# A change to a kernel

A Trainium2 kernel in raw Bass. Each change is traced through the code before it is run; then its result is given, and at the end why.

## The inputs

From the reference program:

~~~python
kernel_name = 'mk_prb_d1_jaxref_r8_5b982f'
~~~

The reference program's inputs, by name, type and shape:

~~~text
L0_attn_x: float32 [2, 512, 512]
L0_attn_wq_w: float32 [512, 512]
L0_attn_wq_b: float32 [512]
L0_attn_wk_w: float32 [16, 512]
L0_attn_wk_b: float32 [16]
L0_attn_wv_w: float32 [16, 512]
L0_attn_wv_b: float32 [16]
L0_attn_wo_w: float32 [512, 512]
L0_attn_wo_b: float32 [512]
L0_ffn_w_gate: float32 [8, 170, 64]
L0_ffn_w_up: float32 [8, 170, 64]
L0_ffn_w_down: float32 [8, 64, 170]
~~~

## The kernel

This version passes the check below. Parts that the changes do not touch are left out, as marked.

~~~python
import numpy as np
import concourse.bass as bass
from concourse import mybir
from contextlib import ExitStack
FP32 = mybir.dt.float32
BF16 = mybir.dt.bfloat16
FP16 = mybir.dt.float16
ALU = mybir.AluOpType
ACT = mybir.ActivationFunctionType
AX = mybir.AxisListType
P = 128
B, T, D = 2, 512, 512
TOK = B * T
NT = TOK // P
TT = T // P
DC = D // P
H, HD = 32, 16
VW = 2 * HD
J, OD, HID = 8, D // 8, 170
F = J * HID
MF = -(-F // P)
FL = F - (MF - 1) * P
GH = 4
NG = B * H // GH
GB = NG // B
GW = GH * T
NB = T // 32
PAIRS = [(0, 0), (0, 1), (0, 2), (1, 0), (1, 1), (2, 0)]
BANDS = len(PAIRS) * HD
ROWS = BANDS + 2
KV = BANDS + HD
QSLOTS = 2
Q_BANK = 2
TAIL = 5
SLOTS = 4
BLOCKS = [(kc, t) for kc in range(TT) for t in range(kc, TT)]
NBLK = len(BLOCKS)
WIDTH = [(TT - kc) * P for kc in range(TT)]
START = [GH * sum(WIDTH[:kc]) for kc in range(TT)]
PW = GH * sum(WIDTH)
DIAG = [s for s, (kc, t) in enumerate(BLOCKS) if kc == t]
QB = 32
NQ = T // QB
VISITS = [[(6, 0, 0), (0, 0, 14 * QB), (5, 1, 0), (1, 1, 12 * QB)], [(4, 0, 0), (2, 0, 10 * QB)], [(7, 0, 0), (3, 1, 0)]]
NV = len(VISITS)
VISIT_AT = {0: 0, 3: 1, 6: 2}
DOWN_BANK = 7
EARLY = 2
MDT_AT = {6: (0, 3), 7: (3, 6), 8: (6, 9), 9: (9, MF)}
ROWS_AT = {10 + 2 * (NV * g + v): (g, v) for g in range(EARLY) for v in range(NV)}
MAXIMA_EARLY = {17: 0}
BY_ACT = (2, 3)
BUILT = [0, DC, 2 * DC - len(BY_ACT), 3 * DC - 2 * len(BY_ACT)]
EXPANDED_AT = {2: (0, 0), 3: (0, 1), 4: (1, 0), 5: (1, 1)}
DOWN_EVEN = [{4: (0, 1), 5: (1, 2), 6: (2, 3), 8: (3, 4), 9: (4, 5)},
             {1: (5, 6), 2: (6, 7), 4: (7, 8), 5: (8, 9), 6: (9, 10), 7: (10, MF)}]
DOWN_ODD = [{0: (0, 1), 1: (1, 2), 2: (2, 3), 4: (3, 4), 5: (4, 5), 6: (5, 6), 8: (6, 7), 9: (7, 8)},
            {0: (8, 9), 1: (9, 10), 2: (10, MF)}]
DOWN_STEPS = 3 * NT // 2
DOWN_ADDED = {3 * j + a: (2 * j + b - 1, n) for j in range(NT // 2) for a, b, n in ((1, 1, 2), (3, 2, 0))}
MAXIMA_AT = 3
SUMS_AT = 3
SUMS_BANK = 6
OUT_BANK = 7
OUT_AT = {k: [(s, k - DOWN_STEPS, c) for c, s in enumerate((4, 6, 8)) if k - DOWN_STEPS < TT]
             + [(1, k - DOWN_STEPS - 1, DC - 1) for _ in range(k > DOWN_STEPS)] for k in range(DOWN_STEPS, NG + 1)}
LATE_AT = {NG - 2: [(4, 4, 0), (5, 4, 1), (6, 5, 0), (7, 5, 1), (8, 6, 0), (9, 6, 1)],
           NG - 1: [(0, 7, 0), (2, 7, 1)],
           NG: [(0, 4, 2), (2, 5, 2), (4, 6, 2), (5, 7, 2)]}
TILE_SETS = (slice(0, 2), slice(2, TT), slice(TT, NT))
LOADED = [0, 1, 2, 3, 4, 4, 5, 5]
KEEP_WARM = 5
EPS = 1e-5
WARM_UPS = 19
XS = 1024.0
HS = 0.125
MASKED = -1e30
def build(nc, x, wqT, wkvT, woT, bq, bkv, bo, wg, wu, wd, signs, bands, out):
    ctx = ExitStack()
    with ctx:
        def sb(name, shape, dt=FP32):
            return ctx.enter_context(nc.sbuf_tensor(name, shape, dt))
        def sem(name):
            return ctx.enter_context(nc.semaphore(name))
# ... lines 85 to 100 left out
        signs_sb = sb("signs_sb", [P, 2, DC, J])
        bands_sb = sb("bands_sb", [BANDS, 2])
        raw = sb("raw", [P, max(3 * F, SLOTS * GW // 2)])
        qstack = raw[0:ROWS, 0:SLOTS * GW // 2].bitcast(BF16)
        mgu = sb("mgu", [P, 2, DC, F], FP16)
        mg, mu = mgu[:, 0], mgu[:, 1]
# ... lines 107 to 115 left out
        kvf = early[0:KV, 2 * D:2 * D + TOK]
        kfirst = early[0:BANDS, TT * D:TT * D + TOK // 2].bitcast(BF16)
        krest = early[0:BANDS, TT * D + TOK // 2:TT * D + TOK // 2 + TOK]
        kcast = early[0:BANDS, TT * D + 3 * TOK // 2:TT * D + 2 * TOK].bitcast(BF16)
        kstack = sb("kstack", [ROWS, TOK], BF16)
        v_sb = sb("v_sb", [P, NT, VW])
# ... lines 122 to 141 left out
        identb = sb("identb", [P, P], BF16)
        pick = sb("pick", [P, QB], BF16)
        maskq = sb("maskq", [P, 2 * QB], BF16)
        negm = sb("negm", [P, 2, NQ])
        mparts = sb("mparts", [P, 2, 2, NQ], BF16)
        mrows = sb("mrows", [2 * NQ, 2, P], BF16)
        rden = sb("rden", [P, 2, NB])
        ps = ctx.enter_context(nc.psum_tensor("ps", [P, 8, 512], FP32))
        q_dram = nc.dram_tensor("q_parts", [3, D, TOK], BF16, kind="Internal").ap()
        m_dram = nc.dram_tensor("minus_maxima", [NG, GH, 2, T], BF16, kind="Internal").ap()
# ... lines 152 to 175 left out
        mrow_ld = [sem("mrow_ld0"), sem("mrow_ld1")]
        rows_ready, rows_used, m1_ready, mparts_ready = sem("rows_ready"), sem("rows_used"), sem("m1_ready"), sem("mparts_ready")
        mt_ready, mt_read, cols_ready, exp_ready = sem("mt_ready"), sem("mt_read"), sem("cols_ready"), sem("exp_ready")
        sel_ready, pv_ready, turned_ready, rden_ready, mean_ready, attnT_ready = (
# ... lines 180 to 183 left out
        def _(sp):
            x_t = x.rearrange("(n p) d -> p n d", p=P)
            def load_x(i):
                tiles = slice(LOADED.index(i), LOADED.index(i) + LOADED.count(i))
                sp.dma_start(x_sb[:, tiles, :], x_t[:, tiles, :]).then_inc(x_ld[i], 16)
            def load_raw(i, w):
                sp.dma_start(raw[:, i * F:(i + 1) * F], w).then_inc(raw_ld[i], 16)
            def store_high(u):
                b, m = u // DC, u % DC
                sp.wait_ge(q1_ready, u + 1)
                sp.dma_start(q_dram[0, m * P:(m + 1) * P, b * T:(b + 1) * T], qhigh[:, u, :]).then_inc(q_out[u], 16)
            def store_low(u):
                b, m = u // DC, u % DC
                sp.wait_ge(q2_ready, u + 1)
                sp.wait_ge(q3_ready, u + 1)
                sp.dma_start(q_dram[1:3, m * P:(m + 1) * P, b * T:(b + 1) * T].rearrange("r p t -> p r t"),
                             qlow[:, u % QSLOTS]).then_inc(q_out[u], 16)
# ... lines 201 to 213 left out
            def load_stack(g):
                sp.wait_ge(q_out[g // 2], 32)
                for r, (part, _) in enumerate(PAIRS):
                    sp.dma_start(
                        qstack[r * HD:(r + 1) * HD, (g % SLOTS) * GW:(g % SLOTS + 1) * GW].rearrange("d (h t) -> d h t", h=GH),
                        q_dram[part, (g % GB) * GH * HD:(g % GB + 1) * GH * HD, (g // GB) * T:(g // GB + 1) * T]
                        .rearrange("(h d) t -> d h t", d=HD)).then_inc(stack_ld[g % 2], 16)
            def load_maxima(g):
                sp.wait_ge(mt_read, g + 1)
                sp.dma_start(m_dram[g].rearrange("h r (s q) -> (r s) h q", q=QB),
                             mrows[:, g % 2, :].rearrange("s (h q) -> s h q", h=GH)).then_inc(mrow_st[g % 2], 16)
                sp.wait_ge(mrow_st[g % 2], 16 * (g // 2 + 1))
                sp.dma_start(qstack[BANDS:ROWS, (g % SLOTS) * GW:(g % SLOTS + 1) * GW].rearrange("r (h x) -> r h x", h=GH),
                             m_dram[g].rearrange("h r x -> r h x")).then_inc(mrow_ld[g % 2], 16)
            out_t = out.rearrange("(n p) d -> p n d", p=P)
            def store(t):
                sp.wait_ge(y_ready, t + 1)
                sp.dma_start(out_t[:, t, :], x_sb[:, t, :]).then_inc(y_out, 16)
# ... lines 232 to 238 left out
            store_low(2)
            sp.wait_ge(stack_ld[0], 16 * len(PAIRS))
            load_stack(2)
            store_low(3)
            sp.wait_ge(stack_ld[1], 16 * len(PAIRS))
            load_stack(3)
            for u in range(4, B * DC):
                store_low(u)
            load_maxima(0)
            for k in range(NG + 1):
                if SLOTS <= k + 3 < NG:
                    sp.wait_ge(cols_ready, NBLK * k)
                    load_stack(k + 3)
                if k + 1 < NG:
# ... lines 253 to 259 left out
        def _(pool):
# ... lines 261 to 265 left out
            pool.wait_ge(filled, 8)
            nc.gpsimd.memset(kstack[BANDS:ROWS, :], 1.0).then_inc(filled, 1)
            pool.wait_ge(filled, 9)
            for m in (identf, ident16, identb):
                nc.gpsimd.affine_select(out=m[:], in_=m[:], compare_op=ALU.not_equal, fill=1.0, base=0,
                                        pattern=[[-1, P]], channel_multiplier=1).then_inc(consts, 1)
            nc.gpsimd.affine_select(out=pick[:], in_=pick[:], compare_op=ALU.not_equal, fill=1.0, base=0,
                                    pattern=[[-1, QB]], channel_multiplier=1).then_inc(consts, 1)
            nc.gpsimd.affine_select(out=maskq[0:QB, :], in_=maskq[0:QB, :], compare_op=ALU.is_ge, fill=MASKED, base=0,
                                    pattern=[[-1, 2 * QB]], channel_multiplier=1).then_inc(consts, 1)
            def rsqrt(t):
                pool.wait_ge(vare_ready, t.stop)
                nc.gpsimd.tensor_tensor(rstd[:, t], vare[:, t], half[:, t], ALU.pow).then_inc(rstd_ready, t.stop - t.start)
            def q_third(u):
                pool.wait_ge(qr_ready, u + 1)
                pool.wait_ge(q2_ready, u + 1)
                nc.gpsimd.tensor_tensor(qlow[:, u % QSLOTS, 1, :], qrest[u], qlow[:, u % QSLOTS, 0, :],
                                        ALU.subtract).then_inc(q3_ready, 1)
            for t in TILE_SETS:
                rsqrt(t)
            pool.wait_ge(bo_ld, 16)
            def hidden_low(m, b, rows):
                n = 2 * m + b
                pool.wait_ge(hid_ready, n + 1)
                pool.wait_ge(hhi_ready, n + 1)
                cols = slice(b * T, (b + 1) * T)
                nc.gpsimd.tensor_tensor(hbuf[0:rows, 1, m, cols], hid[0:rows, b, :],
                                        hbuf[0:rows, 0, m, cols], ALU.subtract).then_inc(hlo_ready, 1)
            pool.wait_ge(xn_ready, NT)
            for m in range(MF):
# ... lines 296 to 304 left out
            def zero_above(g, s):
                kc = BLOCKS[s][0]
                corner = (probs[g % 2][:, START[kc]:START[kc] + GH * WIDTH[kc]]
                          .rearrange("p (h w) -> p h w", h=GH)[:, :, 0:P])
                pool.wait_ge(exp_ready, NBLK * g + s + 1)
                nc.gpsimd.affine_select(out=corner, in_=corner, compare_op=ALU.is_ge, fill=0.0, base=0,
                                        pattern=[[0, GH], [1, P]], channel_multiplier=-1).then_inc(sel_ready, 1)
            def divide(g):
                pool.wait_ge(rden_ready, g + 1)
                if g >= 4:
                    pool.wait_ge(attnT_ready, g // 2 - 1)
                src = turned[:, g % 2, :].rearrange("p (n r) -> p n r", n=NB)[:, :, 0:HD]
                dst = means[:, g // 2 % 2, :].rearrange("p (n r) -> p n r", n=NB)[:, :, g % 2 * HD:(g % 2 + 1) * HD]
                nc.gpsimd.tensor_tensor(dst, src, rden[:, g % 2, :].unsqueeze(2).to_broadcast([P, NB, HD]),
                                        ALU.mult).then_inc(mean_ready, 1)
# ... lines 320 to 329 left out
        def _(act):
# ... lines 331 to 337 left out
            def q_first(u):
                act.wait_ge(q_ready, u + 1)
                nc.scalar.activation(qhigh[:, u, :], ps[:, Q_BANK + u % DC, :], ACT.Identity,
                                     bias=bq_sb[:, u % DC:u % DC + 1]).then_inc(q1_ready, 1)
            def q_second(u):
                act.wait_ge(qr_ready, u + 1)
                if u >= QSLOTS:
                    act.wait_ge(q_out[u - QSLOTS], 32)
                nc.scalar.activation(qlow[:, u % QSLOTS, 0, :], qrest[u], ACT.Copy).then_inc(q2_ready, 1)
            def kv_full(b):
                act.wait_ge(k_ready, b + 1)
                nc.scalar.activation(kvf[:, b * T:(b + 1) * T], ps[0:KV, 6 + b, :], ACT.Identity,
                                     bias=bkv_sb[:, 0:1]).then_inc(kf_ready, 1)
            def k_first():
                act.wait_ge(kf_ready, B)
                nc.scalar.activation(kfirst, kvf[0:BANDS], ACT.Copy).then_inc(k1_ready, 1)
            def k_cast():
                act.wait_ge(kr_ready, 1)
                nc.scalar.activation(kcast, krest, ACT.Copy).then_inc(kc_ready, 1)
            def turned_x(n):
                act.wait_ge(xt_ready, n + 1)
                src = ps[:, n % 2, :].rearrange("p (c q) -> p c q", c=DC)
                nc.scalar.activation(xnT[:, :, n * P:(n + 1) * P], src, ACT.Copy).then_inc(xnT_ready, 1)
            def x_high(b):
                t = slice(b * T, (b + 1) * T)
                act.wait_ge(xnT_ready, (b + 1) * TT)
                for c in range(DC):
                    nc.scalar.activation(xhi[:, c, t], xnT[:, c, t], ACT.Copy, scale=XS).then_inc(xhi_ready, 1)
            def down_sum():
                act.wait_ge(raw_ld[2], 16)
                nc.scalar.activation(md[:, 0, :], raw[:, 2 * F:3 * F], ACT.Abs, accum_out=wsum[:, 2:3]).then_inc(wsum_act, 1)
            def expand(c, kind, dst, ks):
                for k in ks:
                    j = (2 * c) ^ k
                    last = nc.scalar.activation(dst[:, c, k * HID:(k + 1) * HID], tern[:, j * HID:(j + 1) * HID], ACT.Copy,
                                                scale=signs_sb[:, kind, c, k:k + 1])
                if ks[-1] == J - 1:
                    last.then_inc(built_act, 1)
            def expand_down(n):
                if n in EXPANDED_AT:
                    c, part = EXPANDED_AT[n]
                    act.wait_ge(tern_done, 3)
                    expand(BY_ACT[c], 1, md, range(part * J // 2, (part + 1) * J // 2))
# ... lines 381 to 397 left out
            for b in range(B):
                kv_full(b)
            def sigmoid(m, b, rows):
                n = 2 * m + b
                act.wait_ge(gate_ready, n + 1)
                nc.scalar.activation(sig[0:rows, b, :], ps[0:rows, 2 * b, :], ACT.Sigmoid,
                                     scale=gscale[0:rows, 0:1]).then_inc(sig_ready, 1)
            def hidden_high(m, b, rows):
                n = 2 * m + b
                cols = slice(b * T, (b + 1) * T)
                act.wait_ge(hid_ready, n + 1)
                nc.scalar.activation(hbuf[0:rows, 0, m, cols], hid[0:rows, b, :],
                                     ACT.Copy).then_inc(hhi_ready, 1)
# ... lines 411 to 419 left out
            def copy_down(m):
                rows = P if m < MF - 1 else FL
                act.wait_ge(mdt_ready, m + 1)
                nc.scalar.activation(mdT[0:rows, m, :], ps[0:rows, 4 + m % 4, 0:D // 2].bitcast(FP16),
                                     ACT.Copy).then_inc(mdT_ready[0], 1)
# ... lines 425 to 440 left out
            def exponent(g, s):
                kc, t = BLOCKS[s]
                dst = (probs[g % 2][:, START[kc]:START[kc] + GH * WIDTH[kc]]
                       .rearrange("p (h w) -> p h w", h=GH)[:, :, (t - kc) * P:(t - kc + 1) * P])
                act.wait_ge(cols_ready, NBLK * g + s + 1)
                if s == 0 and g >= 2:
                    act.wait_ge(pv_ready, g - 1)
                nc.scalar.activation(dst, ps[:, 4 + s % 2, :].rearrange("p (h q) -> p h q", h=GH), ACT.Exp,
                                     scale=float(HD) ** -0.5).then_inc(exp_ready, 1)
            act.wait_ge(built, BUILT[3])
            act.wait_ge(up_ready, 2 * MF)
# ... lines 452 to 455 left out
        def _(dve):
            def statistics(t):
                for n in range(t.start, t.stop):
                    dve.wait_ge(x_ld[LOADED[n]], 16)
                    nc.vector.bn_stats(stats[:, n, :], x_sb[:, n, :]).then_inc(stats_done, 1)
                for n in range(t.start, t.stop):
                    dve.wait_ge(stats_done, n + 1)
                    nc.vector.bn_aggr(mv[:, n, :], stats[:, n, :]).then_inc(mv_done, 1)
                dve.wait_ge(mv_done, t.stop)
                nc.vector.tensor_scalar(vare[:, t], mv[:, t, 1], EPS, None, ALU.add).then_inc(vare_ready, t.stop - t.start)
            def normalise(t):
                dve.wait_ge(rstd_ready, t.stop)
                for n in range(t.start, t.stop):
                    if n >= TT:
                        dve.wait_ge(xt_ready, n - TT + 1)
                    nc.vector.tensor_scalar(xn[:, n % TT, :], x_sb[:, n, :], mv[:, n, 0:1], rstd[:, n:n + 1],
                                            ALU.subtract, ALU.mult).then_inc(xn_ready, 1)
            def x_low(b):
                dve.wait_ge(xnT_ready, (b + 1) * TT)
                dve.wait_ge(xhi_ready, (b + 1) * DC)
                t = slice(b * T, (b + 1) * T)
                for c in range(DC):
                    last = nc.vector.scalar_tensor_tensor(out=xlo[:, c, t], in0=xnT[:, c, t], scalar=XS,
                                                          in1=xhi[:, c, t], op0=ALU.mult, op1=ALU.subtract)
                last.then_inc(xlo_ready, 1)
            def q_rest(u):
                dve.wait_ge(q1_ready, u + 1)
                nc.vector.scalar_tensor_tensor(out=qrest[u], in0=ps[:, Q_BANK + u % DC, :], scalar=bq_sb[:, u % DC:u % DC + 1],
                                               in1=qhigh[:, u, :], op0=ALU.add, op1=ALU.subtract).then_inc(qr_ready, 1)
            def k_rest():
                dve.wait_ge(k1_ready, 1)
                nc.vector.scalar_tensor_tensor(out=krest, in0=kfirst, scalar=bands_sb[:, 0:1], in1=kvf[0:BANDS],
                                               op0=ALU.mult, op1=ALU.add).then_inc(kr_ready, 1)
            def k_stack():
                dve.wait_ge(kc_ready, 1)
                nc.vector.scalar_tensor_tensor(out=kstack[0:BANDS, :], in0=kcast, scalar=bands_sb[:, 1:2], in1=krest,
                                               op0=ALU.mult, op1=ALU.add).then_inc(kstack_ready, 1)
            def v_copy(b):
                dve.wait_ge(v_ready, b + 1)
                nc.vector.tensor_copy(v_sb[:, b * TT:(b + 1) * TT, 0:HD],
                                      ps[:, 4, b * TT * HD:(b + 1) * TT * HD].rearrange("p (t d) -> p t d", t=TT)).then_inc(vsb_ready, 1)
            def negatives(w):
                if w:
                    dve.wait_ge(built, BUILT[w])
                if w == 2:
                    dve.wait_ge(built_act, len(BY_ACT))
                nc.vector.tensor_scalar(neg[:], raw[:, w * F:(w + 1) * F], nthr[:, w:w + 1], None,
                                        ALU.is_lt).then_inc(neg_done, 1)
            def ternary(w):
                dve.wait_ge(neg_done, w + 1)
                nc.vector.scalar_tensor_tensor(out=tern[:], in0=raw[:, w * F:(w + 1) * F], scalar=thr[:, w:w + 1], in1=neg[:],
                                               op0=ALU.is_gt, op1=ALU.subtract).then_inc(tern_done, 1)
                dve.wait_ge(tern_done, w + 1)
            def expand(c, kind, dst, ks=range(J)):
                for k in ks:
                    j = (2 * c) ^ k
                    last = nc.vector.tensor_scalar(dst[:, c, k * HID:(k + 1) * HID], tern[:, j * HID:(j + 1) * HID],
                                                   signs_sb[:, kind, c, k:k + 1], None, ALU.mult)
                if ks[-1] == J - 1:
                    last.then_inc(built, 1)
            nc.vector.memset(zeros, 0.0).then_inc(zeros_ready, 1)
            statistics(TILE_SETS[0])
# ... lines 518 to 520 left out
            def raw_sum(w):
                dve.wait_ge(raw_ld[w], 16)
                nc.vector.tensor_reduce(wsum[:, w:w + 1], raw[:, w * F:(w + 1) * F], axis=AX.X, op=ALU.add,
                                        apply_absolute_value=True).then_inc(wsum_ready, 1)
            def thresholds(w, bank, col):
                nc.vector.tensor_scalar(nthr[:, w], ps[:, bank, col], -0.5 / (2 * F * OD), None, ALU.mult).then_inc(thr_ready, 1)
                nc.vector.tensor_scalar(thr[:, w], ps[:, bank, col], 0.5 / (2 * F * OD), None, ALU.mult).then_inc(thr_ready, 1)
            def scales():
                nc.vector.tensor_scalar(gscale[:], thr[:, 0:1], 2.0 / XS, None, ALU.mult).then_inc(schain, 1)
                nc.vector.tensor_scalar(fprod[:], thr[:, 0:1], thr[:, 1:2], 8.0 / HS, ALU.mult, ALU.mult).then_inc(schain, 1)
                dve.wait_ge(schain, 2)
                nc.vector.tensor_scalar(fscale[:], fprod[:], thr[:, 2:3], None, ALU.mult).then_inc(scales_ready, 1)
# ... lines 533 to 564 left out
            q_rest(7)
            def hidden(m, b, rows, first=False):
                n = 2 * m + b
                dve.wait_ge(sig_ready, n + 1)
                nc.vector.scalar_tensor_tensor(out=gated[0:rows, b, :], in0=ps[0:rows, 2 * b, :], scalar=HS / (XS * XS),
                                               in1=sig[0:rows, b, :], op0=ALU.mult, op1=ALU.mult).then_inc(gated_ready, 1)
                dve.wait_ge(gated_ready, n + 1)
                dve.wait_ge(up_ready, n + 1)
                if not first:
                    dve.wait_ge(hlo_ready, n - 1)
                nc.vector.tensor_tensor(hid[0:rows, b, :], ps[0:rows, 2 * b + 1, :], gated[0:rows, b, :],
                                        ALU.mult).then_inc(hid_ready, 1)
            hidden(0, 0, P, first=True)
            k_rest()
            negatives(2)
            hidden(0, 1, P, first=True)
            ternary(2)
            def copy_down(m):
                dve.wait_ge(mdt_ready, m + 1)
                nc.vector.tensor_copy(mdT[:, m, :], ps[:, 4 + m % 4, 0:D // 2].bitcast(FP16)).then_inc(mdT_ready[1], 1)
            def add_down(tile):
                dve.wait_ge(down_ready, tile + 1)
                row = x_sb[:, tile, :]
                nc.vector.scalar_tensor_tensor(out=row, in0=ps[:, DOWN_BANK, :], scalar=fscale[:, 0:1], in1=row,
                                               op0=ALU.mult, op1=ALU.add).then_inc(down_used, 1)
            def add_output(t):
                dve.wait_ge(o_ready, t + 1)
                bank = OUT_BANK if t < TT else t - TT
                nc.vector.tensor_tensor(x_sb[:, t, :], ps[:, bank, :], x_sb[:, t, :], ALU.add).then_inc(y_ready, 1)
            def maxima(g, v):
                dve.wait_ge(rows_ready, NV * g + v + 1)
                for a, pair, col in VISITS[v]:
                    bank, keys = 4 * (g < EARLY) + 2 * pair, 2 * QB * (a + 1)
                    last = nc.vector.tensor_reduce(negm[:, g % 2, 2 * a:2 * a + 2], ps[:, bank:bank + 2, col:col + keys],
                                                   axis=AX.X, op=ALU.max, negate=True)
                last.then_inc(rows_used, 1)
            def split_maxima(g):
                dve.wait_ge(rows_used, NV * (g + 1))
                if g >= 2:
                    dve.wait_ge(mt_ready, g - 1)
                flat = negm[:, g % 2]
                nc.vector.tensor_copy(mparts[:, g % 2, 0, :], flat).then_inc(m1_ready, 1)
                dve.wait_ge(m1_ready, g + 1)
                nc.vector.tensor_tensor(mparts[:, g % 2, 1, :], flat, mparts[:, g % 2, 0, :],
                                        ALU.subtract).then_inc(mparts_ready, 1)
            def copy_maxima(g):
                dve.wait_ge(mt_ready, g + 1)
                if g >= 2:
                    dve.wait_ge(mrow_st[g % 2], 16 * (g // 2))
                nc.vector.tensor_copy(mrows[:, g % 2, :], ps[0:2 * NQ, 4 * (g + 1 < EARLY) + 3, 0:P // 2].bitcast(BF16)).then_inc(mt_read, 1)
            def turn_sums(g):
                dve.wait_ge(pv_ready, g + 1)
                if g >= 2:
                    dve.wait_ge(mean_ready, g - 1)
                nc.vector.transpose(turned[:, g % 2, :], ps[:, SUMS_BANK, :]).then_inc(turned_ready, 1)
                dve.wait_ge(turned_ready, g + 1)
                nc.vector.reciprocal(rden[:, g % 2, :],
                                     turned[:, g % 2, :].rearrange("p (n r) -> p n r", n=NB)[:, :, HD]).then_inc(rden_ready, 1)
            def turn_means(u):
                dve.wait_ge(mean_ready, 2 * u + 2)
                nc.vector.transpose(attnT[:, u % DC, u // DC * T:(u // DC + 1) * T], means[:, u % 2, :]).then_inc(attnT_ready, 1)
            for m in range(1, MF):
                for b in range(B):
                    hidden(m, b, P if m < MF - 1 else FL)
                    if B * m + b == 2:
                        for a in range(B):
                            v_copy(a)
                    if B * m + b == 3:
                        k_stack()
                    if B * m + b in EXPANDED_AT:
                        c, part = EXPANDED_AT[B * m + b]
                        expand(c, 1, md, range(part * J // 2, (part + 1) * J // 2))
                    for a in range(*MDT_AT.get(B * m + b, (0, 0))):
                        if a % 2:
                            copy_down(a)
                    if B * m + b in ROWS_AT:
                        g, n = ROWS_AT[B * m + b]
                        maxima(g, n)
                        if n == NV - 1:
                            split_maxima(g)
                    if B * m + b in MAXIMA_EARLY:
                        copy_maxima(MAXIMA_EARLY[B * m + b])
            dve.wait_ge(xb_ready, NT)
            dve.wait_ge(q_ready, B * DC)
            dve.wait_ge(k_ready, B)
            dve.wait_ge(xhi_ready, B * DC)
            for k in range(NG + 1):
                for v in range(NV):
                    if v == 1 and k + 1 < NG:
                        copy_maxima(k + 1)
                    if k + EARLY < NG:
                        maxima(k + EARLY, v)
                    if v == 2 and k + EARLY < NG:
                        split_maxima(k + EARLY)
                    if k in DOWN_ADDED and DOWN_ADDED[k][1] == v:
                        add_down(DOWN_ADDED[k][0])
                    if v == 0 and k > DOWN_STEPS:
                        add_output(k - DOWN_STEPS - 1)
                    if v == 1 and k:
                        turn_sums(k - 1)
                if k and k % 2 == 0:
                    turn_means(k // 2 - 1)
            for t in range(TT, NT):
                add_output(t)
        @block.tensor
        def _(pe):
            pe.wait_ge(zeros_ready, 1)
            for _ in range(WARM_UPS):
                nc.tensor.matmul(ps[:, 7, :], zeros[:, 0:P], zeros, start=True, stop=True)
            pe.wait_ge(consts, 5)
            def transposes(n):
                pe.wait_ge(xn_ready, n + 1)
                if n >= 2:
                    pe.wait_ge(xnT_ready, n - 1)
                for c in range(DC):
                    last = nc.tensor.transpose(ps[:, n % 2, c * P:(c + 1) * P], xn[:, n % TT, c * P:(c + 1) * P], identf[:])
                last.then_inc(xt_ready, 1)
            def project_q(u):
                b, m = u // DC, u % DC
                if b:
                    pe.wait_ge(q1_ready, m + 1)
                    pe.wait_ge(qr_ready, m + 1)
                for c in range(DC):
                    last = nc.tensor.matmul(ps[:, Q_BANK + m, :], wq_sb[:, c, m * P:(m + 1) * P], xnT[:, c, b * T:(b + 1) * T],
                                            start=c == 0, stop=c == DC - 1)
                last.then_inc(q_ready, 1)
            def project_kv(b):
                for c in range(DC):
                    last = nc.tensor.matmul(ps[0:KV, 6 + b, :], wkv_sb[:, c, :], xnT[:, c, b * T:(b + 1) * T],
                                            start=c == 0, stop=c == DC - 1)
                last.then_inc(k_ready, 1)
            def transpose_v(b):
                for i in range(TT):
                    at = b * TT + i
                    last = nc.tensor.transpose(ps[:, 4, at * HD:(at + 1) * HD], kvf[BANDS:KV, at * P:(at + 1) * P],
                                               identf[BANDS:KV, BANDS:KV])
                last.then_inc(v_ready, 1)
            def keep_warm():
                for _ in range(KEEP_WARM):
                    nc.tensor.matmul(ps[:, 7, :], zeros[:, 0:P], zeros, start=True, stop=True)
            for n in range(TT):
                transposes(n)
# ... lines 707 to 712 left out
            pe.wait_ge(wsum_ready, 2)
            nc.tensor.matmul(ps[:, 7, 0:2], ones[:], wsum[:, 0:2], start=True, stop=True).then_inc(total_ready, 1)
            project_q(2)
            for n in range(TT, NT):
# ... lines 717 to 720 left out
            pe.wait_ge(wsum_act, 1)
            nc.tensor.matmul(ps[:, 0, 0:1], ones[:], wsum[:, 2:3], start=True, stop=True).then_inc(total_ready, 1)
            for u in range(5, B * DC):
                project_q(u)
            pe.wait_ge(wkv_ld, 16)
            pe.wait_ge(thr_ready, 2)
            for b in range(B):
                project_kv(b)
            def hidden(m, b, rows, first=False):
                n = 2 * m + b
                t = slice(b * T, (b + 1) * T)
                if first:
                    pe.wait_ge(xlo_ready, b + 1)
                    if b:
                        pe.wait_ge(q1_ready, DC + 2)
                        pe.wait_ge(qr_ready, DC + 2)
                    else:
                        pe.wait_ge(thr_ready, 4)
                else:
                    pe.wait_ge(hid_ready, n - 1)
                for w, bank, ready in ((mg, 2 * b, gate_ready), (mu, 2 * b + 1, up_ready)):
                    if first:
                        pe.wait_ge(built, BUILT[bank % 2 + 1])
                        if bank % 2:
                            pe.wait_ge(built_act, len(BY_ACT))
                    for c in range(DC):
                        for h, xh in enumerate((xhi, xlo)):
                            last = nc.tensor.matmul(ps[0:rows, bank, :], w[:, c, m * P:m * P + rows], xh[:, c, t],
                                                    start=c == 0 and h == 0, stop=c == DC - 1 and h == 1)
                    last.then_inc(ready, 1)
            def transpose_down(m):
                rows = P if m < MF - 1 else FL
                if m == 0:
                    pe.wait_ge(built, BUILT[3])
                    pe.wait_ge(built_act, 2 * len(BY_ACT))
                    pe.wait_ge(q1_ready, B * DC)
                    pe.wait_ge(qr_ready, B * DC)
                    pe.wait_ge(kf_ready, B)
                    pe.wait_ge(vsb_ready, B)
                if m >= 4:
                    pe.wait_ge(mdT_ready[m % 2], (m - 4) // 2 + 1)
                for c in range(DC):
                    last = nc.tensor.transpose(ps[0:rows, 4 + m % 4, c * P // 2:(c + 1) * P // 2].bitcast(FP16),
                                               md[:, c, m * P:m * P + rows], ident16[:])
                last.then_inc(mdt_ready, 1)
            def down(tile, first, end):
                if first == 0 and tile:
                    pe.wait_ge(down_used, tile)
                elif first == 0:
                    pe.wait_ge(rows_used, NV * EARLY)
                    pe.wait_ge(hlo_ready, 2 * MF)
                    pe.wait_ge(hhi_ready, 2 * MF)
                for m in range(first, end):
                    rows = P if m < MF - 1 else FL
                    for h in range(2):
                        last = nc.tensor.matmul(ps[:, DOWN_BANK, :], hbuf[0:rows, h, m, tile * P:(tile + 1) * P], mdT[0:rows, m, :],
                                                start=m == 0 and h == 0, stop=m == MF - 1 and h == 1, skip_group_check=True)
                if end == MF:
                    last.then_inc(down_ready, 1)
            def scores_by_row(g, v):
                if g == 0 and v == 0:
                    pe.wait_ge(kstack_ready, 1)
                    pe.wait_ge(mdT_ready[0], -(-MF // 2))
                    pe.wait_ge(mdT_ready[1], MF // 2)
                if g == EARLY and v == 0:
                    pe.wait_ge(hid_ready, 2 * MF)
                if v == 0:
                    pe.wait_ge(stack_ld[g % 2], 16 * len(PAIRS) * (g // 2 + 1))
                if g or v:
                    pe.wait_ge(rows_used, NV * g + v)
                if g and v == NV - 1:
                    pe.wait_ge(mt_read, g)
                base = 4 * (g < EARLY)
                for a, pair, col in VISITS[v]:
                    end = col + 2 * QB * (a + 1)
                    for odd in range(2):
                        for h in range(GH):
                            nc.tensor.matmul(ps[h * QB:(h + 1) * QB, base + 2 * pair + odd, end - (2 - odd) * QB:end], pick[:],
                                             maskq[:, 0:(2 - odd) * QB], start=col == 0, stop=False, skip_group_check=True)
                for a, pair, col in VISITS[v]:
                    for odd in range(2):
                        keys = QB * (2 * a + odd + 1)
                        for h in range(GH):
                            at_q = (g % SLOTS) * GW + h * T + keys - QB
                            last = nc.tensor.matmul(ps[h * QB:(h + 1) * QB, base + 2 * pair + odd, col:col + keys], qstack[0:BANDS, at_q:at_q + QB],
                                                    kstack[0:BANDS, (g // GB) * T:(g // GB) * T + keys],
                                                    start=False, stop=True, skip_group_check=True)
                last.then_inc(rows_ready, 1)
            def turn_maxima(g):
                pe.wait_ge(mparts_ready, g + 1)
                pe.wait_ge(rows_used, min(NV * (g + 1) + 1, NV * NG))
                if g:
                    pe.wait_ge(mt_read, g)
                nc.tensor.transpose(ps[0:2 * NQ, 4 * (g + 1 < EARLY) + 3, 0:P // 2].bitcast(BF16),
                                    mparts[:, g % 2].rearrange("p a s -> p (a s)"), identb[:]).then_inc(mt_ready, 1)
            def scores_by_column(g, s):
                kc, t = BLOCKS[s]
                if g == 0 and s == 0:
                    pe.wait_ge(rows_used, NV * EARLY)
                if s == 0:
                    pe.wait_ge(mrow_ld[g % 2], 16 * (g // 2 + 1))
                if g or s >= 2:
                    pe.wait_ge(exp_ready, NBLK * g + s - 1)
                at_k = (g // GB) * T + kc * P
                qs = qstack[:, (g % SLOTS) * GW:(g % SLOTS + 1) * GW].rearrange("r (h q) -> r h q", h=GH)
                nc.tensor.matmul(ps[:, 4 + s % 2, :].rearrange("p (h q) -> p h q", h=GH), kstack[:, at_k:at_k + P],
                                 qs[:, :, t * P:(t + 1) * P], start=True, stop=True).then_inc(cols_ready, 1)
            def weighted_sums(g):
                pe.wait_ge(exp_ready, NBLK * (g + 1))
                pe.wait_ge(sel_ready, len(DIAG) * (g + 1))
                if g:
                    pe.wait_ge(turned_ready, g)
                for kc in range(TT):
                    for h in range(GH):
                        at = START[kc] + h * WIDTH[kc]
                        last = nc.tensor.matmul(ps[h * VW:(h + 1) * VW, SUMS_BANK, kc * P:T], v_sb[:, g // GB * TT + kc, :],
                                                probs[g % 2][:, at:at + WIDTH[kc]], start=kc == 0, stop=kc == TT - 1,
                                                skip_group_check=True)
                last.then_inc(pv_ready, 1)
            def project_out(t, c):
                bank = OUT_BANK if t < TT else t - TT
                if c == 0:
                    pe.wait_ge(wo_ld, 16)
                    if t == 0:
                        pe.wait_ge(down_used, NT)
                    elif t < TT:
                        pe.wait_ge(y_ready, t)
                    elif t == TT:
                        pe.wait_ge(rows_used, NV * NG)
                        pe.wait_ge(mt_read, NG)
                pe.wait_ge(attnT_ready, t // TT * DC + c + 1)
                last = nc.tensor.matmul(ps[:, bank, :], attnT[:, c, t * P:(t + 1) * P], wo_sb[:, c, :],
                                        start=c == 0, stop=c == DC - 1, skip_group_check=True)
                if c == DC - 1:
                    last.then_inc(o_ready, 1)
            for b in range(B):
                hidden(0, b, P, first=True)
            pe.wait_ge(kf_ready, B)
            pe.wait_ge(q1_ready, DC + 3)
            pe.wait_ge(qr_ready, DC + 3)
            for b in range(B):
                transpose_v(b)
            for m in range(1, MF):
                for b in range(B):
                    hidden(m, b, P if m < MF - 1 else FL)
                    for a in range(*MDT_AT.get(B * m + b, (0, 0))):
                        transpose_down(a)
                    if B * m + b in ROWS_AT:
                        scores_by_row(*ROWS_AT[B * m + b])
                    if B * m + b in MAXIMA_EARLY:
                        turn_maxima(MAXIMA_EARLY[B * m + b])
            for k in range(NG + 1):
                for s in range(NBLK):
                    if k < NG:
                        scores_by_column(k, s)
                    if k + 1 < NG and s == MAXIMA_AT:
                        turn_maxima(k + 1)
                    if k + EARLY < NG and s in VISIT_AT:
                        scores_by_row(k + EARLY, VISIT_AT[s])
                    if k and s == SUMS_AT:
                        weighted_sums(k - 1)
                    j, phase = k // 3, k % 3
                    if j < NT // 2 and phase < 2 and s in DOWN_EVEN[phase]:
                        down(2 * j, *DOWN_EVEN[phase][s])
                    if j < NT // 2 and phase == 2 and s in DOWN_ODD[0]:
                        down(2 * j + 1, *DOWN_ODD[0][s])
                    if 0 < j <= NT // 2 and phase == 0 and s in DOWN_ODD[1]:
                        down(2 * j - 1, *DOWN_ODD[1][s])
                    for at, t, c in OUT_AT.get(k, []) + LATE_AT.get(k, []):
                        if at == s:
                            project_out(t, c)
            for t in range(TT, NT):
                project_out(t, DC - 1)
def octonion_signs():
    s = np.zeros((J, J, J), np.float32)
    s[0, 0, 0] = 1.0
    for i in range(1, J):
        s[0, i, i] = s[i, 0, i] = 1.0
        s[i, i, 0] = -1.0
    for a, b, c in [(1, 2, 3), (1, 4, 5), (1, 7, 6), (2, 4, 6), (2, 5, 7), (3, 4, 7), (3, 6, 5)]:
        for p, q, r in ((a, b, c), (b, c, a), (c, a, b)):
            s[p, q, r], s[q, p, r] = 1.0, -1.0
    return s
def slots(w, component_last):
    w = w.transpose(0, 2, 1) if component_last else w
    halves = [w[[j ^ h for j in range(J)]].transpose(1, 0, 2).reshape(OD, F) for h in range(2)]
    return np.ascontiguousarray(np.concatenate(halves, 0))
def kernel(**inputs):
# ... lines 909 to 913 left out
    for c in range(DC):
        for h in range(2):
            for k in range(J):
                rows = slice(h * OD, (h + 1) * OD)
                i = 2 * c + h
                signs[rows, 0, c, k] = s[i ^ k, i, k]
                signs[rows, 1, c, k] = s[i ^ k, k, i]
    bands = np.zeros((BANDS, 2), np.float32)
    for r, (_, part) in enumerate(PAIRS):
        bands[r * HD:(r + 1) * HD, 0:part] = -1.0
    arrays = {
        "x": a["attn_x"].reshape(TOK, D),
        "wqT": a["attn_wq_w"].T,
        "wkvT": np.concatenate([a["attn_wk_w"].T] * len(PAIRS) + [a["attn_wv_w"].T], 1),
        "woT": a["attn_wo_w"].T.reshape(DC, 2, GH, HD, D).transpose(0, 2, 1, 3, 4).reshape(D, D),
        "bq": a["attn_wq_b"].reshape(DC, P).T,
        "bkv": np.concatenate([a["attn_wk_b"]] * len(PAIRS) + [a["attn_wv_b"]]).reshape(KV, 1),
        "bo": a["attn_wo_b"],
        "wg": slots(a["ffn_w_gate"], True),
# ... lines 933 to 939 left out
    args = [nc.dram_tensor(k, v.shape, mybir.dt.from_np(v.dtype), kind="ExternalInput").ap() for k, v in arrays.items()]
    out = nc.dram_tensor("out", (TOK, D), FP32, kind="ExternalOutput").ap()
# ... lines 942 to 945 left out
~~~

## The check

Each version is built for the chip and then run in the instruction-level simulator with its race detector on. The run must end, and the outputs must be finite and agree with the reference within bounds. A version can fail by a data race, a semaphore race, a deadlock, NaN or inf, wrong values, a read of memory that it has not written, or a refusal by the build. The simulator fills memory that was never written with NaN and refuses most reads of bytes that still belong to an earlier tile.

## Change 1, to the kernel above

~~~diff
--- before.py
+++ after.py
@@ -41,13 +41,16 @@
 DIAG = [s for s, (kc, t) in enumerate(BLOCKS) if kc == t]
 QB = 32
 NQ = T // QB
-VISITS = [[(6, 0, 0), (0, 0, 14 * QB), (5, 1, 0), (1, 1, 12 * QB)], [(4, 0, 0), (2, 0, 10 * QB)], [(7, 0, 0), (3, 1, 0)]]
-NV = len(VISITS)
+UNITS = [(0, ((3, 0), (2, 8 * QB))), (0, ((4, 0), (1, 10 * QB))), (2, ((6, 0), (0, 14 * QB))), (0, ((7, 0),)), (2, ((5, 0),))]
+NU = len(UNITS)
+FREE = [-1, 1, 0, 2, 3]
+VISITS = [(0,), (1, 2), (3, 4)]
+TURN_BANK, TURN_COL = 1, T - P // 2
 VISIT_AT = {0: 0, 3: 1, 6: 2}
 DOWN_BANK = 7
 EARLY = 2
 MDT_AT = {6: (0, 3), 7: (3, 6), 8: (6, 9), 9: (9, MF)}
-ROWS_AT = {10 + 2 * (NV * g + v): (g, v) for g in range(EARLY) for v in range(NV)}
+ROWS_AT = {10 + 2 * (len(VISITS) * g + v): (g, v) for g in range(EARLY) for v in range(len(VISITS))}
 MAXIMA_EARLY = {17: 0}
 BY_ACT = (2, 3)
 BUILT = [0, DC, 2 * DC - len(BY_ACT), 3 * DC - 2 * len(BY_ACT)]
@@ -591,15 +594,17 @@
                 dve.wait_ge(o_ready, t + 1)
                 bank = OUT_BANK if t < TT else t - TT
                 nc.vector.tensor_tensor(x_sb[:, t, :], ps[:, bank, :], x_sb[:, t, :], ALU.add).then_inc(y_ready, 1)
-            def maxima(g, v):
-                dve.wait_ge(rows_ready, NV * g + v + 1)
-                for a, pair, col in VISITS[v]:
-                    bank, keys = 4 * (g < EARLY) + 2 * pair, 2 * QB * (a + 1)
+            def maxima(g, n):
+                dve.wait_ge(rows_ready, NU * g + n + 1)
+                first, blocks = UNITS[n]
+                bank = 4 * (g < EARLY) + first
+                for a, col in blocks:
+                    keys = 2 * QB * (a + 1)
                     last = nc.vector.tensor_reduce(negm[:, g % 2, 2 * a:2 * a + 2], ps[:, bank:bank + 2, col:col + keys],
                                                    axis=AX.X, op=ALU.max, negate=True)
                 last.then_inc(rows_used, 1)
             def split_maxima(g):
-                dve.wait_ge(rows_used, NV * (g + 1))
+                dve.wait_ge(rows_used, NU * (g + 1))
                 if g >= 2:
                     dve.wait_ge(mt_ready, g - 1)
                 flat = negm[:, g % 2]
@@ -611,7 +616,7 @@
                 dve.wait_ge(mt_ready, g + 1)
                 if g >= 2:
                     dve.wait_ge(mrow_st[g % 2], 16 * (g // 2))
-                nc.vector.tensor_copy(mrows[:, g % 2, :], ps[0:2 * NQ, 4 * (g + 1 < EARLY) + 3, 0:P // 2].bitcast(BF16)).then_inc(mt_read, 1)
+                nc.vector.tensor_copy(mrows[:, g % 2, :], ps[0:2 * NQ, 4 * (g + 1 < EARLY) + TURN_BANK, TURN_COL:T].bitcast(BF16)).then_inc(mt_read, 1)
             def turn_sums(g):
                 dve.wait_ge(pv_ready, g + 1)
                 if g >= 2:
@@ -638,9 +643,10 @@
                         if a % 2:
                             copy_down(a)
                     if B * m + b in ROWS_AT:
-                        g, n = ROWS_AT[B * m + b]
-                        maxima(g, n)
-                        if n == NV - 1:
+                        g, v = ROWS_AT[B * m + b]
+                        for n in VISITS[v]:
+                            maxima(g, n)
+                        if v == len(VISITS) - 1:
                             split_maxima(g)
                     if B * m + b in MAXIMA_EARLY:
                         copy_maxima(MAXIMA_EARLY[B * m + b])
@@ -649,19 +655,27 @@
             dve.wait_ge(k_ready, B)
             dve.wait_ge(xhi_ready, B * DC)
             for k in range(NG + 1):
-                for v in range(NV):
-                    if v == 1 and k + 1 < NG:
-                        copy_maxima(k + 1)
-                    if k + EARLY < NG:
-                        maxima(k + EARLY, v)
-                    if v == 2 and k + EARLY < NG:
-                        split_maxima(k + EARLY)
-                    if k in DOWN_ADDED and DOWN_ADDED[k][1] == v:
-                        add_down(DOWN_ADDED[k][0])
-                    if v == 0 and k > DOWN_STEPS:
-                        add_output(k - DOWN_STEPS - 1)
-                    if v == 1 and k:
-                        turn_sums(k - 1)
+                rows, down_added = k + EARLY < NG, DOWN_ADDED.get(k)
+                if rows:
+                    maxima(k + EARLY, 0)
+                if down_added and down_added[1] == 0:
+                    add_down(down_added[0])
+                if k > DOWN_STEPS:
+                    add_output(k - DOWN_STEPS - 1)
+                if k + 1 < NG:
+                    copy_maxima(k + 1)
+                if rows:
+                    maxima(k + EARLY, 1)
+                    maxima(k + EARLY, 2)
+                if k:
+                    turn_sums(k - 1)
+                if rows:
+                    maxima(k + EARLY, 3)
+                    maxima(k + EARLY, 4)
+                if down_added and down_added[1]:
+                    add_down(down_added[0])
+                if rows:
+                    split_maxima(k + EARLY)
                 if k and k % 2 == 0:
                     turn_means(k // 2 - 1)
             for t in range(TT, NT):
@@ -767,7 +781,7 @@
                 if first == 0 and tile:
                     pe.wait_ge(down_used, tile)
                 elif first == 0:
-                    pe.wait_ge(rows_used, NV * EARLY)
+                    pe.wait_ge(rows_used, NU * EARLY)
                     pe.wait_ge(hlo_ready, 2 * MF)
                     pe.wait_ge(hhi_ready, 2 * MF)
                 for m in range(first, end):
@@ -777,46 +791,47 @@
                                                 start=m == 0 and h == 0, stop=m == MF - 1 and h == 1, skip_group_check=True)
                 if end == MF:
                     last.then_inc(down_ready, 1)
-            def scores_by_row(g, v):
-                if g == 0 and v == 0:
+            def scores_by_row(g, n):
+                if g == 0 and n == 0:
                     pe.wait_ge(kstack_ready, 1)
                     pe.wait_ge(mdT_ready[0], -(-MF // 2))
                     pe.wait_ge(mdT_ready[1], MF // 2)
-                if g == EARLY and v == 0:
+                if g == EARLY and n == 0:
                     pe.wait_ge(hid_ready, 2 * MF)
-                if v == 0:
+                if n == 0:
                     pe.wait_ge(stack_ld[g % 2], 16 * len(PAIRS) * (g // 2 + 1))
-                if g or v:
-                    pe.wait_ge(rows_used, NV * g + v)
-                if g and v == NV - 1:
+                if NU * g + FREE[n] > 0:
+                    pe.wait_ge(rows_used, NU * g + FREE[n])
+                if g and n == 3:
                     pe.wait_ge(mt_read, g)
-                base = 4 * (g < EARLY)
-                for a, pair, col in VISITS[v]:
+                first, blocks = UNITS[n]
+                bank = 4 * (g < EARLY) + first
+                for a, col in blocks:
                     end = col + 2 * QB * (a + 1)
                     for odd in range(2):
                         for h in range(GH):
-                            nc.tensor.matmul(ps[h * QB:(h + 1) * QB, base + 2 * pair + odd, end - (2 - odd) * QB:end], pick[:],
+                            nc.tensor.matmul(ps[h * QB:(h + 1) * QB, bank + odd, end - (2 - odd) * QB:end], pick[:],
                                              maskq[:, 0:(2 - odd) * QB], start=col == 0, stop=False, skip_group_check=True)
-                for a, pair, col in VISITS[v]:
+                for a, col in blocks:
                     for odd in range(2):
                         keys = QB * (2 * a + odd + 1)
                         for h in range(GH):
                             at_q = (g % SLOTS) * GW + h * T + keys - QB
-                            last = nc.tensor.matmul(ps[h * QB:(h + 1) * QB, base + 2 * pair + odd, col:col + keys], qstack[0:BANDS, at_q:at_q + QB],
+                            last = nc.tensor.matmul(ps[h * QB:(h + 1) * QB, bank + odd, col:col + keys], qstack[0:BANDS, at_q:at_q + QB],
                                                     kstack[0:BANDS, (g // GB) * T:(g // GB) * T + keys],
                                                     start=False, stop=True, skip_group_check=True)
                 last.then_inc(rows_ready, 1)
             def turn_maxima(g):
                 pe.wait_ge(mparts_ready, g + 1)
-                pe.wait_ge(rows_used, min(NV * (g + 1) + 1, NV * NG))
+                pe.wait_ge(rows_used, min(NU * (g + 1) + 1, NU * NG))
                 if g:
                     pe.wait_ge(mt_read, g)
-                nc.tensor.transpose(ps[0:2 * NQ, 4 * (g + 1 < EARLY) + 3, 0:P // 2].bitcast(BF16),
+                nc.tensor.transpose(ps[0:2 * NQ, 4 * (g + 1 < EARLY) + TURN_BANK, TURN_COL:T].bitcast(BF16),
                                     mparts[:, g % 2].rearrange("p a s -> p (a s)"), identb[:]).then_inc(mt_ready, 1)
             def scores_by_column(g, s):
                 kc, t = BLOCKS[s]
                 if g == 0 and s == 0:
-                    pe.wait_ge(rows_used, NV * EARLY)
+                    pe.wait_ge(rows_used, NU * EARLY)
                 if s == 0:
                     pe.wait_ge(mrow_ld[g % 2], 16 * (g // 2 + 1))
                 if g or s >= 2:
@@ -846,7 +861,7 @@
                     elif t < TT:
                         pe.wait_ge(y_ready, t)
                     elif t == TT:
-                        pe.wait_ge(rows_used, NV * NG)
+                        pe.wait_ge(rows_used, NU * NG)
                         pe.wait_ge(mt_read, NG)
                 pe.wait_ge(attnT_ready, t // TT * DC + c + 1)
                 last = nc.tensor.matmul(ps[:, bank, :], attnT[:, c, t * P:(t + 1) * P], wo_sb[:, c, :],
@@ -866,17 +881,20 @@
                     for a in range(*MDT_AT.get(B * m + b, (0, 0))):
                         transpose_down(a)
                     if B * m + b in ROWS_AT:
-                        scores_by_row(*ROWS_AT[B * m + b])
+                        g, v = ROWS_AT[B * m + b]
+                        for n in VISITS[v]:
+                            scores_by_row(g, n)
                     if B * m + b in MAXIMA_EARLY:
                         turn_maxima(MAXIMA_EARLY[B * m + b])
             for k in range(NG + 1):
                 for s in range(NBLK):
                     if k < NG:
                         scores_by_column(k, s)
+                    if k + EARLY < NG and s in VISIT_AT:
+                        for n in VISITS[VISIT_AT[s]]:
+                            scores_by_row(k + EARLY, n)
                     if k + 1 < NG and s == MAXIMA_AT:
                         turn_maxima(k + 1)
-                    if k + EARLY < NG and s in VISIT_AT:
-                        scores_by_row(k + EARLY, VISIT_AT[s])
                     if k and s == SUMS_AT:
                         weighted_sums(k - 1)
                     j, phase = k // 3, k % 3
~~~

### Trace

1. The diff in order.
- Constants: `VISITS`/`NV` give way to `UNITS` (5 entries), `NU`, `FREE`, and `VISITS` as unit lists. `TURN_BANK, TURN_COL` = 1, 448. `ROWS_AT` keeps keys 10 to 20.
- `maxima`, `split_maxima`: one unit per `rows_ready`/`rows_used` increment.
- `copy_maxima`: reads bank 5 (g=0) or 1 (g≥1), columns 448:512.
- DVE early loop: runs the units of a visit. DVE main loop: reordered.
- `down`, `scores_by_column`, `project_out`: thresholds use NU.
- `scores_by_row`: banks from `UNITS`, wait from `FREE`, `mt_read` wait only for `n == 3`.
- `turn_maxima`: new place, threshold in NU.
- PE early loop: units. PE main loop: rows now before `turn_maxima`.

2. Geometry. Here `keys = 64*(a+1)`.
- Unit 0: a=3 at 0:256, a=2 at 256:448, banks 0,1.
- Unit 1: a=4 at 0:320, a=1 at 320:448, banks 0,1.
- Unit 2: a=6 at 0:448, a=0 at 448:512, banks 2,3.
- Unit 3: a=7 at 0:512, banks 0,1.
- Unit 4: a=5 at 0:384, banks 2,3.

All eight values of a occur once, so `negm` is filled. The base adds 4 for g<2. The transposed output is 32 partitions by 128 bf16, which is 64 fp32 words: exactly 448:512. The slice and the bitcast are legal, and the run is even and aligned.

3. Do the accumulation flags still work with two blocks in a bank? The masks go first: the col 0 block has start=True and clears the bank's bits, while the second block's mask overwrites under clear bits. The score matmuls then add on the mask columns and overwrite elsewhere. Both blocks' masks precede both blocks' scores, so no clear falls inside a group. This closes.

4. Are the banks free per `FREE`?
- Unit 0 waits 5g-1: the previous group's unit 3 has been read (banks 0,1).
- Unit 1 waits 5g+1: unit 0 read.
- Unit 2 waits 5g: previous unit 4 read.
- Unit 3 waits 5g+2: unit 1 read.
- Unit 4 waits 5g+3: unit 2 read.

For g=0, units 0 and 2 get no wait from `FREE`, but `mdT_ready` covers banks 4 to 7. For g=2, unit 0 has `hid_ready` 22 for banks 0 to 3. Against other score units this closes. The turned maxima are a separate reader.

5. Main loop, k=0. PE at s=0 issues unit 0 of g=2, and at s=3 units 1 and 2, then `turn_maxima(1)`, waiting rows_used ≥ 11 (unit 0 of g=2 read). Could the transpose into bank 1 meet the DVE read of unit 1 in the same bank? DVE runs `maxima(2,0)`, `copy_maxima(1)` waiting mt_ready 2, then `maxima(2,1)`. The unit 1 read therefore follows the transpose. The transpose clears bits in quadrant 0, but the Trainium skill (PSUM page) says that only bits go and bytes remain. Unit 1 is complete by then, and unit 3 starts with start=True. This closes.

6. Can unit 3 of g=2 overwrite columns 448:512 before the copy? `if g and n == 3: pe.wait_ge(mt_read, g)` requires 2 copies, 0 and 1. Closed. A middle trip k=7 has the same order: unit 3 of g=9 waits mt_read 9, which covers copy 8.

7. Early phase, where the PE order differs. With MF=11 the steps reach 21. `ROWS_AT`: 10, 12, 14 give g=0 visits 0 to 2; 16, 18, 20 give g=1. `MAXIMA_EARLY = {17: 0}` is unchanged. PE order is therefore: step 16 unit 0 of g=1; step 17 `turn_maxima(0)` into bank 4*(1<2)+1 = 5, columns 448:512; step 18 `hidden(9, 0)`, then units 1 and 2 of g=1. Here the transpose comes before unit 1, the reverse of step 5.

8. What does `turn_maxima(0)` wait for? mparts_ready 1 and rows_used min(6, 80) = 6, reached by `maxima(1, 0)` at step 16. No deadlock, and unit 0 has been read.

9. Is `copy_maxima(0)` ordered before unit 1 of g=1? The copy is the DVE read of `ps[0:32, 5, 448:512]` at step 17, placed after DVE `hidden(17)` and `maxima(1,0)`. Unit 1 writes banks 4 and 5, with h=0 on partitions 0:32. Its waits: `NU * g + FREE[n]` = 6, so rows_used ≥ 6, already met by the step 16 increment, before the copy. The `mt_read` wait is skipped because n=1. The `stack_ld` wait is only for n=0. PE `hidden` with n=18 waits `hid_ready` ≥ 17, which DVE `hidden(16)` gives, also before the copy. No other wait stands in PE between the transpose and unit 1.

10. Consequence. PE writes bank 5, quadrant 0, columns 0:448, and DVE reads bank 5, quadrant 0, columns 448:512, with no ordering. The bytes are disjoint, yet the Trainium skill (PSUM page) says a TensorE write and a VectorE access to one bank × quadrant collide even at disjoint columns. In the old code, the turned maxima were in bank 7; visit 1 of g=1 used banks 4,5, and the last visit, which wrote bank 7, had the `mt_read` wait. The old order was closed and this one is open. The sixteen 512-column matmuls of `hidden(9,0)` probably give the copy time in practice, but that is timing, not a semaphore order.

11. Remaining PE and DVE order. DVE `turn_sums(k-1)` precedes units 3 and 4, while PE issues `weighted_sums(k-1)` at s=3 after the turn. `add_down` with n=0 needs the odd tile finished at s=2, before s=3, so the copy that follows is not starved. `split_maxima(k+2)` ends iteration k, and its turn is in iteration k+1. No cycle appears.

12. End. At k=14, `turn_maxima(15)` waits min(81,80) = 80 at s=3; `project_out(4,0)` at s=4 waits rows_used 80 and mt_read 16, which `copy_maxima(15)` supplies. The first `down` and the first column block wait rows_used 10, so banks 4 to 7 have been read. Values remain right.

13. Weighing. Only step 10 stays open: a certain missing order between `copy_maxima(0)` and unit 1 of g=1 on PSUM bank 5. The bytes differ and the likely timing keeps them apart, so a detector that looks only at bytes or at actual overlap would let it through. A detector that judges ordering by bank should report it. The forecast is a data race in the form of a PSUM bank conflict.

Verdict before the run: it fails with a data race (chance of passing: 36 in 100).

### Result

The version failed with a data race.

~~~text
PsumBankConflict: PSUM bank conflict (core 0): PE WRITE(ps) and the earlier DVE READ(ps) both use PSUM bank 5, partitions 0-31, and nothing orders them: the earlier instruction is DVE instruction #181 and engine PE is only synchronized with DVE instructions through #178.
Prior Instruction I-1512 : DVE TensorCopy wait:S[mt_ready]>=1 out=[dt.bfloat16@mrows_set:[[256, 32], [1, 128]]] in=[dt.bfloat16@ps_set+6016:[[8192, 32], [1, 128]]]  update:S[mt_read]++1
Current Instruction I-2690 :  PE Matmult out=[dt.float32@ps_set+2848:[[4096, 32], [1, 32]]] in=[dt.bfloat16@maskq_set:[[64, 128], [1, 32]], dt.bfloat16@pick_set:[[32, 128], [1, 32]]] start_tensor_calc=True stop_tensor_calc=False tile_size=(128, 32) tile_position=(0, 0) 
~~~

## Trying a fix

Step 10 found it: DVE #181 is `copy_maxima(0)`; the PE write at 2848, bank 5 column 288, is unit 1's mask. That unit needs `mt_read` 1 for g=1 only: for g≥2 `turn_maxima(g - 1)` follows it, so waiting for g there would deadlock.

~~~diff
--- before.py
+++ after.py
@@ -803,5 +803,5 @@
                 if NU * g + FREE[n] > 0:
                     pe.wait_ge(rows_used, NU * g + FREE[n])
-                if g and n == 3:
+                if g and n == 3 or 0 < g < EARLY and n == 1:
                     pe.wait_ge(mt_read, g)
                 first, blocks = UNITS[n]
~~~

Unit 1 of g=1 now waits for `mt_read` 1, which the conflicting copy itself raises. That copy needs `turn_maxima(0)`, issued on PE at step 17, before unit 1 at step 18, so no cycle arises. Unit 3 keeps its wait, which guards bank 1 in the main loop. Bank reuse by `FREE` and the rearranged DVE order appear closed; the remaining risk is a later ordering fault hidden by this early stop. Chance of passing: 90 in 100.

The patched version passed the check.

The run confirms that the added wait removes the conflict and that no deadlock or further fault shows; the patched version was not run on a chip. It cures the fault: unit 1 of g=1 now starts after `copy_maxima(0)`. It gives up the overlap of that unit, and of the PE work queued behind it, with the copy. The wait of unit 3 for g=1 is now redundant. Moving turn 0 to bank 6 or 7 instead would not be enough alone: unit 2 of g=1 writes both banks after the turn, so it would need the same wait.

## Why change 1 failed

The rule is in the message and in the Trainium skill's PSUM page: order is needed per bank and 32-partition quadrant, even for disjoint columns. Before the change, the first visit of g=1 wrote the turned maxima's bank 7 before turn 0. After the turn, of the visits of g=1 only the last wrote it, and `if g and v == NV - 1` made that visit wait for `mt_read`. On a chip nothing in the failing version holds the two apart; an overlap would raise `PSUM_COLLISION` and could corrupt the copied maxima. The sixteen matmuls between them likely hide it; not run.

The trace in hindsight. The forecast of the trace was right. Steps 7 to 9 decided it, and step 10 named the same bank, quadrant and instruction pair that the message prints. One detail of step 11 is loose: for even k from 2 to 12, `turn_means` follows `split_maxima(k + EARLY)` in DVE's trip, so the split does not end it; the verdict does not depend on this. The recount agrees: `hid_ready` 17 for `hidden(9, 0)`, and 2 x 4 x 2 = 16 matmuls between the transpose and unit 1. Step 13's doubt, whether the detector judges by bank or by bytes, is settled: it reports the missing order for disjoint columns. No step named a second fault, and the patched version showed none. Steps 7 to 10 rest on printed lines; step 4's use of `mdT_ready` also relies on ACT calls of `copy_down` that are left out.

To carry over. When turned data moves to another PSUM bank, list every later access by another engine to that bank and quadrant in both the early and the steady phase, and check that each is ordered after the copy, by the copy's own semaphore or through other waits, even at disjoint columns.
